# A change to a kernel

A Trainium2 kernel in Tile. Each change is traced through the code before it is run; then its result is given, and at the end why.

## The inputs

From the reference program:

~~~python
kernel_name = 'mk_seq_postln_d4_jaxref_r8_78e143'
~~~

The reference program's inputs, by name, type and shape:

~~~text
L0_attn_x: float32 [1, 1024, 256]
L0_attn_Wq: float32 [256, 2048]
L0_attn_Wk: float32 [256, 512]
L0_attn_Wv: float32 [256, 512]
L0_attn_Wo: float32 [2048, 256]
L0_attn_lam: float32 [16]
L0_ffn_Wr: float32 [256, 8]
L0_ffn_Wg: float32 [8, 256, 256]
L0_ffn_Wu: float32 [8, 256, 256]
L0_ffn_Wd: float32 [8, 256, 256]
L1_attn_Wq: float32 [256, 2048]
L1_attn_bq: float32 [2048]
L1_attn_Wk: float32 [256, 2048]
L1_attn_bk: float32 [2048]
L1_attn_Wv: float32 [256, 2048]
L1_attn_bv: float32 [2048]
L1_attn_Wo: float32 [2048, 256]
L1_attn_bo: float32 [256]
L1_ffn_w_gate_up: float32 [2048, 256]
L1_ffn_w_proj: float32 [256, 1024]
L2_attn_W_qkv: float32 [768, 256]
L2_attn_W_proj: float32 [256, 256]
L2_ffn_gate_W_packed: int32 [2048, 128]
L2_ffn_gate_scales: float32 [2048, 8]
L2_ffn_up_W_packed: int32 [2048, 128]
L2_ffn_up_scales: float32 [2048, 8]
L2_ffn_down_W_packed: int32 [256, 1024]
L2_ffn_down_scales: float32 [256, 64]
L3_attn_Wq: float32 [2048, 256]
L3_attn_Wk: float32 [512, 256]
L3_attn_Wv: float32 [512, 256]
L3_attn_Wo: float32 [256, 2048]
L3_attn_q_scale: float32 [128]
L3_attn_k_scale: float32 [128]
L3_ffn_router_w: float32 [64, 256]
L3_ffn_gate_up_proj: float32 [64, 128, 256]
L3_ffn_down_proj: float32 [64, 256, 64]
L3_ffn_shared_gate_w: float32 [64, 256]
L3_ffn_shared_up_w: float32 [64, 256]
L3_ffn_shared_down_w: float32 [256, 64]
L3_ffn_shared_expert_gate_w: float32 [1, 256]
~~~

## The kernel

This version passes the check below. Parts that the changes do not touch are left out, as marked.

~~~python
import math
from contextlib import ExitStack, contextmanager
import ml_dtypes
import numpy as np
import concourse.bass as bass
import concourse.tile as tile
from concourse import mybir
from concourse._compat import with_exitstack
from concourse.masks import make_causal_mask, make_identity
F32 = mybir.dt.float32
BF16 = mybir.dt.bfloat16
I32 = mybir.dt.int32
# ... lines 13 to 16 left out
P = 128
T = 1024
NT = T // P
D = 256
NC = D // P
HALF = 512
PAD = 64
NEG = -1e30
LN_EPS = 1e-5
class Kit:
    def __init__(self, ctx, tc):
        self.tc, self.nc = tc, tc.nc
        self.count = 0
        sizes = {
            "const": 1, "state": 1, "w": 10, "st": 16,
        }
        self.pools = {
            n: ctx.enter_context(tc.tile_pool(name=n, bufs=b)) for n, b in sizes.items()
        }
        self.constants()
    @contextmanager
    def scope(self, wide=2, **sizes):
        sizes = sizes or dict(q=5, k=5, v=12, pt=3, p4=4, ot=6, t2=8)
        with ExitStack() as ctx:
            for n, b in sizes.items():
                self.pools[n] = ctx.enter_context(
                    self.tc.tile_pool(name=f"{n}_{self.count}", bufs=b, reuse_waits="tile")
# ... lines 44 to 52 left out
    def tile(self, pool, shape, dtype=F32, tag=None, bufs=None):
        self.count += 1
        tag = tag or pool
        return self.pools[pool].tile(
            list(shape), dtype, tag=tag, name=f"{tag}_{self.count}", bufs=bufs
        )
    def wide(self):
        return self.tile("wide", [P, 2 * HALF])
    def bank(self):
        return self.tile("bank", [P, HALF])
    def weights(self, shape, source):
        t = self.tile("w", shape)
        self.nc.sync.dma_start(out=t, in_=source)
        return t
    def constants(self):
        nc = self.nc
        def const(tag, shape, dtype=F32):
            return self.tile("const", shape, dtype, tag)
        self.ident = const("ident", [P, P])
# ... lines 72 to 76 left out
        for h in range(2):
            rows = slice(h * 64, h * 64 + 64)
            nc.gpsimd.memset(mask, 0.0)
            for first in range(2):
                sides = ((h * 64 - 1, 1, -1), (PAD - h * 64, -1, 1))
                for base, step, mult in ((-PAD, 1, 0),) if first else sides:
# ... lines 83 to 86 left out
                for b in range(2):
                    if first == 0:
                        nc.gpsimd.tensor_copy(self.near[rows, b], mask[rows])
                    if first == 0 or b == 0:
                        nc.gpsimd.tensor_copy(self.near_first[rows, b], mask[rows])
        self.same = const("same", [P, P], BF16)
        for h in (0, 64):
            rows = slice(h, h + 64)
            nc.gpsimd.tensor_copy(
                self.same[rows].rearrange("p (a n) -> p a n", a=2),
                self.ident[rows, rows].unsqueeze(1).to_broadcast([64, 2, 64]),
            )
        self.ones = const("ones", [P, 1])
        nc.gpsimd.memset(self.ones, 1.0)
        self.blocks = const("blocks", [P, P], BF16)
        nc.gpsimd.memset(self.blocks, 0.0)
        for h in (0, 64):
            nc.gpsimd.memset(self.blocks[h : h + 64, h : h + 64], 1.0)
        iota = const("iota_i", [P, 8], I32)
        nc.gpsimd.iota(iota, pattern=[[1, 8]], base=0, channel_multiplier=0)
        self.iota8 = const("iota", [P, 8])
        nc.gpsimd.tensor_copy(self.iota8, iota)
        self.eps = {}
        for e in (LN_EPS, float(np.finfo(np.float32).eps), 1e-6, 128e-6):
            self.eps[e] = const(f"eps{len(self.eps)}", [P, 1])
            nc.gpsimd.memset(self.eps[e], e)
# ... lines 113 to 118 stand in the diff
        for c in range(NC):
            self.nc.tensor.matmul(
                out, lhsT=weight(c), rhs=self.xcols(c, lo, n), start=c == 0, stop=c == NC - 1
            )
    def project_rows(self, out, weight, lo, n=P):
        for c in range(NC):
            self.nc.tensor.matmul(
                out, lhsT=self.xcols(c, lo, n), rhs=weight(c), start=c == 0, stop=c == NC - 1
            )
    def transpose_x(self, split=False):
        for t in range(0, NT, 2):
            ps = self.bank()
            for c in range(NC):
                for i in range(2):
                    at = (c * 2 + i) * P
                    cols = slice(c, D, 2) if split else slice(c * P, (c + 1) * P)
                    self.nc.tensor.transpose(
                        ps[:, at : at + P], self.x[:, t + i, cols], self.ident
                    )
            self.nc.vector.tensor_copy(
                self.xT[:, :, PAD + t * P : PAD + (t + 2) * P],
                ps.rearrange("p (c n) -> p c n", c=NC),
            )
    def layernorm(self):
        nc = self.nc
        stats = self.tile("st", [P, NT, 2])
        for t in range(NT):
            six = self.tile("st", [P, 6])
            nc.vector.bn_stats(six, self.x[:, t, :])
            nc.vector.bn_aggr(stats[:, t, :], six)
        rstd = self.rsqrt(stats[:, :, 1], NT, LN_EPS)
        for t in range(NT):
            nc.vector.tensor_scalar(
# ... lines 152 to 171 stand in the diff
            top = low
        probs = self.tile("p4", [P, 2 * HALF])
        nc.scalar.activation(
# ... lines 175 to 183 stand in the diff
            ps = self.bank()
            for i in range(n):
                self.nc.tensor.transpose(
                    ps[:, i * P : (i + 1) * P],
                    probs[:, (lo + i) * P : (lo + i + 1) * P], self.ident,
                )
            self.nc.scalar.copy(
                pts[lo // 4][:, :n, slot * P : (slot + 1) * P],
                ps[:, : n * P].rearrange("p (b q) -> p b q", b=n),
            )
    def scores(self, query, key, n):
        s = self.wide()
        for lo in range(0, n, HALF):
            m = min(HALF, n - lo)
            self.nc.tensor.matmul(
# ... lines 199 to 218 stand in the diff
        for i, (size, gate, up, down, more) in enumerate(chunks):
            for half in range(2):
                g, u = self.bank()[:size], self.bank()[:size]
                self.project(g, gate, half * HALF, HALF)
                self.project(u, up, half * HALF, HALF)
                h = hidden(g, u, half, more)
                for m in range(NC):
                    nc.tensor.matmul(
                        acc[m][:, half * HALF : (half + 1) * HALF],
                        lhsT=down[:, m * P : (m + 1) * P], rhs=h,
                        start=i == 0, stop=i == count - 1,
                    )
        return acc
    def add_ffn(self, acc, scale=None):
        nc = self.nc
        yT = []
        for m in range(NC):
            y = self.tile("p4", [P, T])
            for half in range(2):
                cols = slice(half * HALF, (half + 1) * HALF)
                (nc.scalar.copy if half else nc.vector.tensor_copy)(y[:, cols], acc[m][:, cols])
            yT.append(y)
        for t in range(NT):
            ps = self.bank()[:, :D]
            for m in range(NC):
                nc.tensor.transpose(
                    ps[:, m * P : (m + 1) * P], yT[m][:, t * P : (t + 1) * P], self.ident
                )
            if scale is None:
                self.add_rows(t, ps)
            else:
                nc.vector.scalar_tensor_tensor(
                    self.x[:, t, :], ps, scale[:, t : t + 1], self.x[:, t, :],
                    ALU.mult, ALU.add,
                )
    def transpose_comb(self, parts, n):
        combT = self.tile("w", [3 * n, T], BF16)
        for half in range(2):
            ps = self.bank()[: 3 * n]
            for i in range(4):
                self.nc.tensor.transpose(
                    ps[:, i * P : (i + 1) * P],
                    parts[:, half * 4 + i].rearrange("p s e -> p (s e)"), self.ident,
# ... lines 262 to 264 left out
    def split3(self, parts, x, shape):
        nc = self.nc
        short = self.tile("st", shape, BF16, tag="short", bufs=2)
        for i in range(2):
            nc.vector.tensor_copy(short, x)
            nc.vector.tensor_copy(parts[i], short)
            nc.vector.tensor_tensor(parts[2], x, short, ALU.subtract)
            x = parts[2]
    def selector(self, n):
        t = self.tile("st", [3 * n, n], BF16, tag=f"select{n}", bufs=1)
        for i in range(3):
            cols = self.ident[: 3 * n, i * n : (i + 1) * n]
            if i == 0:
                self.nc.gpsimd.tensor_copy(t, cols)
# ... lines 279 to 284 stand in the diff
    wk, wq, wo = [None] * 2, [None] * 4, [None] * 4
    def load_keys(i):
        wk[i] = k.weights(
            [P, NC, 512],
            a["L0_attn_Wk"][:, i * 512 : (i + 1) * 512].rearrange("(c p) f -> p c f", p=P),
        )
    def load(g):
        cols = slice(g * 512, (g + 1) * 512)
        wq[g] = k.weights(
            [P, NC, 512], a["L0_attn_Wq"][:, cols].rearrange("(c p) f -> p c f", p=P)
        )
        wo[g] = k.weights(
            [P, 4, D], a["L0_attn_Wo"][cols, :].rearrange("(h p) m -> p h m", p=P)
        )
# ... lines 299 to 301 left out
    load(0)
    wv = k.weights([P, NC, 512], a["L0_attn_Wv"].rearrange("(c p) f -> p c f", p=P))
    lam = k.tile("rope", [P, 4, 2], tag="lam", bufs=1)
    for pair in range(2):
        nc.sync.dma_start(
            out=lam[pair * 64 : pair * 64 + 64],
            in_=a["L0_attn_lam"].rearrange("(g p r) -> g p r", g=4, p=2)[:, pair, :]
            .unsqueeze(0).to_broadcast([64, 4, 2]),
# ... lines 310 to 312 left out
    load(1)
    def rotated(weight, half, first, second, scale):
        parts = []
        for i in range(2):
            ps = k.bank()
            k.project(ps, lambda c: weight(i, c), half * HALF, HALF)
# ... lines 319 to 332 left out
    keys, queries = {}, {}
    def operands(g, half):
        if half == 0:
            keys[g] = [k.tile("k", [P, PAD + T]) for _ in range(2)]
            for kt in keys[g]:
                nc.gpsimd.memset(kt[:, :PAD], 0.0)
        cols = slice(PAD + half * HALF, PAD + (half + 1) * HALF)
# ... lines 340 to 343 left out
        queries[g, half] = [k.tile("q", [P, 8, 2, 64]) for _ in range(2)]
# ... lines 345 to 350 left out
    def make_values(t):
        vt = k.tile("v", [P, 512])
        ps = k.bank()
        k.project_rows(ps, lambda c: wv[:, c, :], t * P)
        nc.scalar.copy(vt, ps)
        odd.append(vt)
        vt = k.tile("v", [P, 512])
        if t == 0:
            nc.gpsimd.memset(vt[:64], 0.0)
        else:
            nc.sync.dma_start(out=vt[:64], in_=odd[t - 1][64:])
        nc.sync.dma_start(out=vt[64:], in_=odd[t][:64])
        even.append(vt)
    runs = [(g, half) for g in range(4) for half in range(2)]
    for _ in operands(*runs[0]):
        pass
    diffs = {}
    units = [(g, t) for g in range(4) for t in range(NT)]
    ahead = iter(())
    for i in range(len(units) + 2):
        if i < len(units):
            g, t = units[i]
            if t % 4 == 0:
                for _ in ahead:
                    pass
                at = i // 4 + 1
# ... lines 377 to 387 left out
def attn0_probs(k, t, g, queries, keys, lam):
    nc = k.nc
    sc = k.wide()
    for r in range(2):
        rows = slice(r * 64, r * 64 + 64)
# ... lines 393 to 398 left out
    sc = sc.rearrange("p (r f b n) -> p r f b n", r=2, f=2, b=2)
    for f in range(2):
        for b in range(2):
            for r in range(2):
                rows = slice(r * 64, r * 64 + 64)
# ... lines 404 to 409 left out
    st = k.tile("st", [P, 5, 8])
    top, total = st[:, 0, :], st[:, 1, :]
# ... lines 412 to 415 left out
    for r in range(2):
        for f in range(2):
            for b in range(2):
                at = r * 4 + f * 2 + b
                nc.scalar.activation(
                    e[:, r, f, b, :], sc[:, r, f, b, :], AF.Exp, bias=top[:, at : at + 1],
                    accum_out=total[:, at : at + 1],
                )
    by = total.rearrange("p (r f b) -> p r f b", r=2, f=2)
    factor, sums, norm = (st[:, 2 + i, :4].rearrange("p (r b) -> p r b", r=2) for i in range(3))
# ... lines 426 to 441 left out
    norm = st[:, 4, :4]
# ... lines 443 to 446 left out
def attn0_values(k, t, g, four, values, wo):
    nc = k.nc
    ps = k.bank()
    for i in range(4):
        nc.tensor.transpose(ps[:, i * P : (i + 1) * P], four[:, i, :], k.ident)
    pt = k.tile("pt", [P, 2, 2, P])
# ... lines 453 to 460 left out
    oT = k.tile("ot", [P, 4, 2, 64])
# ... lines 462 to 471 left out
def project_heads(k, b, oT, wo):
    y = k.bank()[:, :D]
    for h in range(4):
        k.nc.tensor.matmul(
            y, lhsT=oT[:, h * P : (h + 1) * P], rhs=wo[:, h, :], start=h == 0, stop=h == 3
        )
    k.add_rows(b, y)
def ffn0(k, a):
    nc = k.nc
    wr = k.weights([P, NC, 8], a["L0_ffn_Wr"].rearrange("(c p) e -> p c e", p=P))
    ps = k.bank()[:, : NT * 8].rearrange("p (t e) -> p t e", t=NT)
    for t in range(NT):
        k.project_rows(ps[:, t, :], lambda c: wr[:, c, :], t * P)
    logits, top, comb, other = (
        t.rearrange("p (t e) -> p t e", t=NT)
        for t in (k.tile("st", [P, NT * 8], tag="route", bufs=6) for _ in range(4))
    )
    nc.vector.tensor_copy(logits, ps)
    which = k.tile("st", [P, NT * 8], U32, tag="route", bufs=6)
# ... lines 491 to 494 left out
    st = k.tile("st", [P, 4, NT], tag="route", bufs=6)
# ... lines 496 to 511 left out
    parts = k.tile("t2", [P, NT, 3, 8])
# ... lines 513 to 515 left out
    def chunks():
        wd = None
        for e in range(8):
            gu = k.tile("w", [P, 2, NC, 256])
            for i, n in enumerate(("L0_ffn_Wg", "L0_ffn_Wu")):
                nc.sync.dma_start(out=gu[:, i], in_=a[n][e].rearrange("(c p) f -> p c f", p=P))
            if e % 2 == 0:
                rows = a["L0_ffn_Wd"][e : e + 2]
                wd = k.weights([P, 4, D], rows.rearrange("e (i p) h -> p (e i) h", p=P))
            for i in range(2):
                cols = slice(i * P, (i + 1) * P)
                yield (
                    P, lambda c, w=gu, s=cols: w[:, 0, c, s], lambda c, w=gu, s=cols: w[:, 1, c, s],
                    wd[:, (e % 2) * 2 + i, :], e,
                )
    def hidden(g, u, half, e):
        by = spread(k, select[:, e : e + 1].to_broadcast([24, P]), combT, half)
        s, h = k.tile("t2", [P, HALF]), k.tile("t2", [P, HALF])
        nc.scalar.activation(s, g, AF.Silu)
        nc.vector.scalar_tensor_tensor(h, s, 7.0, u, ALU.min, ALU.mult)
        nc.vector.tensor_tensor(h, by, h, ALU.mult)
        return h
    k.add_ffn(k.ffn(chunks(), 16, hidden))
def spread(k, select, combT, half):
    by = k.bank()[: select.shape[1]]
    k.nc.tensor.matmul(
        by, lhsT=select, rhs=combT[:, half * HALF : (half + 1) * HALF], start=True, stop=True
    )
    return by
def attn1(k, a):
    nc = k.nc
    scale = 1.0 / math.sqrt(128)
# ... lines 548 to 624 stand in the diff
    nc.sync.dma_start(out=raw, in_=source)
    raw = raw if len(shape) == 2 else raw.rearrange("p a b -> p (a b)")
    w, size, mean, wide = (k.tile("t2", [P, HALF], BF16, tag="t1", bufs=4) for _ in range(4))
    nc.vector.tensor_copy(w, raw)
    nc.scalar.activation(size, w, AF.Abs)
    ps = k.bank()
    nc.tensor.matmul(ps, lhsT=k.blocks, rhs=size, start=True, stop=True)
    least = float(ml_dtypes.bfloat16(1e-8))
    nc.vector.tensor_scalar(mean, ps, 1.0 / 64, least, ALU.mult, ALU.max)
    limit, above, below = (k.tile("t2", [P, HALF]) for _ in range(3))
    nc.vector.tensor_scalar(limit, mean, 257.0 / 512, None, ALU.mult)
# ... lines 636 to 640 left out
    nc.gpsimd.tensor_tensor(wide, w, wide, ALU.add)
    nc.gpsimd.tensor_copy(out, wide)
def ffn1(k, a):
    nc = k.nc
    squares = k.tile("p4", [P, T])
    def chunks():
        for j in range(2):
            gate, up = (k.tile("w", [P, NC, 512]) for _ in range(2))
            for i, w in ((0, gate), (2, up)):
                cols = slice((i + j) * 512, (i + j + 1) * 512)
                for c in range(NC):
                    rows = a["L1_ffn_w_gate_up"][c * P : (c + 1) * P, cols]
                    ternary(k, rows, [P, 512], w[:, c, :])
            down = k.tile("w", [P, 4, D])
            for i in range(0, 4, 2):
                rows = a["L1_ffn_w_proj"][(4 * j + i) * P : (4 * j + i + 2) * P, :]
                ternary(
                    k, rows.rearrange("(n p) h -> p n h", p=P), [P, 2, D],
                    down[:, i : i + 2, :].rearrange("p n h -> p (n h)"),
                )
            for i in range(4):
                cols = slice(i * P, (i + 1) * P)
# ... lines 663 to 666 left out
    def hidden(g, u, half, i):
        s, h = (k.tile("t2", [P, HALF]) for _ in range(2))
        nc.scalar.activation(s, g, AF.Silu)
        nc.vector.tensor_tensor(h, s, u, ALU.mult)
        cols = squares[:, half * HALF : (half + 1) * HALF]
        if i == 0:
            nc.gpsimd.tensor_tensor(cols, h, h, ALU.mult)
        else:
            sq = k.tile("t2", [P, HALF])
# ... lines 676 to 679 left out
    ps = k.bank()[:, :NT]
# ... lines 681 to 685 left out
    norm = k.rsqrt(ps, NT, float(np.finfo(np.float32).eps), 1.0 / 1024)
    k.add_ffn(acc, norm)
def attn2(k, a):
    nc = k.nc
    wq, wk = (
# ... lines 691 to 693 left out
    wv = k.weights([P, NC, D], a["L2_attn_Wv"].rearrange("(c p) f -> p c f", p=P))
    wo = k.weights([P, 4, D], a["L2_attn_W_proj"].rearrange("(h p) m -> p h m", p=P))
    mark = k.tile("const", [P, 1], tag="mark")
    nc.vector.tensor_reduce(mark, k.ident[:, 16::32], axis=AX.X, op=ALU.add)
    pick = k.tile("const", [P, P], tag="pick")
# ... lines 699 to 702 left out
    tops = [k.tile("const", [P, 4, P], tag=f"tops{i}") for i in range(2)]
    for t in tops:
        nc.gpsimd.memset(t, 0.0)
    queries, keys, values = [], [], []
    for ch in range(4):
        cols = slice(ch * P, (ch + 1) * P)
        qt, kt = k.tile("q", [P, T]), k.tile("k", [P, T])
# ... lines 710 to 720 left out
    for t in range(NT):
        vt = k.tile("v", [P, 16, 32])
        nc.gpsimd.memset(vt[:, :, 16:], 0.0)
        nc.gpsimd.memset(vt[:, :, 16:17], 1.0)
        ps = k.bank()[:, :D]
# ... lines 726 to 728 left out
    def rows(j):
        return slice(32 * j, 32 * j + 32)
    def maxima(ch, half, top):
        for s in range(4):
            b = 4 * half + s
            to = [top[:, s, pair * 64 + 16 : pair * 64 + 64 : 32] for pair in range(2)]
            st = k.tile("st", [P, 2, 2, 2]) if half else None
            for i, lo in enumerate((0, HALF)[: half + 1]):
                n = min(HALF, (b + 1) * P - lo)
                for pair in (1, 0):
                    part = st[:, pair, i, :] if half else to[pair]
                    sc = k.wide().rearrange("p (j n) -> p j n", j=2)
# ... lines 741 to 757 left out
        ps = k.bank()
        for s in range(4):
            nc.tensor.transpose(ps[:, s * P : (s + 1) * P], top[:, s, :], k.ident)
        cols = queries[ch][:, half * HALF : (half + 1) * HALF]
        nc.vector.tensor_tensor(cols, cols, ps, ALU.add)
        yield
    def attend(ch, half, out):
        def apply(b, pt):
            lo = max(0, b - 4 * half) * P
            for j in range(4):
                at = (4 * ch + j) * 32
                nc.tensor.matmul(
                    out[rows(j), lo:], lhsT=values[b][:, at : at + 32], rhs=pt[:, j, lo:],
                    start=b == 0, stop=b == 4 * half + 3,
                )
        before = None
        for b in range(4 * half + 4):
            diag = b - 4 * half
            lo = max(0, diag) * P
            pt = k.tile("pt", [P, 4, HALF])
            for pair in range(2):
                sc = k.wide().rearrange("p (j n) -> p j n", j=2)
                for i in range(2):
                    j = 2 * pair + i
                    nc.tensor.matmul(
                        sc[:, i, lo:], lhsT=keys[ch][rows(j), b * P : (b + 1) * P],
                        rhs=queries[ch][rows(j), half * HALF + lo : (half + 1) * HALF],
                        start=True, stop=True,
                    )
                two = pt[:, 2 * pair : 2 * pair + 2, :]
                nc.scalar.activation(two[:, :, lo:], sc[:, :, lo:], AF.Exp)
                if diag >= 0:
                    part = two[:, :, lo : lo + P]
                    nc.gpsimd.affine_select(
                        out=part, in_=part, compare_op=ALU.is_ge, fill=0.0, base=0,
                        pattern=[[0, 2], [1, P]], channel_multiplier=-1,
                    )
                yield
            if before:
                apply(*before)
            before = b, pt
        apply(*before)
    def finish(ch, half, out, outs):
        sums = k.tile("ot", [P, HALF])
        nc.scalar.copy(sums, out)
        ps = k.bank()
        nc.tensor.matmul(ps, lhsT=pick, rhs=sums, start=True, stop=True)
        inv = k.tile("t2", [P, HALF])
        nc.vector.reciprocal(inv, ps)
        nc.gpsimd.tensor_tensor(sums, sums, inv, ALU.mult)
        outs.append(sums)
        if ch < 3:
            return
        for s in range(4):
            y = k.bank()[:, :D]
            for i in range(4):
                nc.tensor.matmul(
                    y, lhsT=outs[i][:, s * P : (s + 1) * P], rhs=wo[:, i, :],
                    start=i == 0, stop=i == 3,
                )
            k.add_rows(4 * half + s, y)
    units = [(ch, half) for half in range(2) for ch in range(4)]
    outs = {0: [], 1: []}
    for _ in maxima(*units[0], tops[0]):
        pass
    for i, (ch, half) in enumerate(units):
        ahead = maxima(*units[i + 1], tops[(i + 1) % 2]) if i + 1 < len(units) else iter(())
        out = k.bank()
        for _ in attend(ch, half, out):
            next(ahead, None)
        for _ in ahead:
# ... lines 829 to 832 left out
    by = k.tile("t2", [P, HALF])
    nc.vector.tensor_scalar(by, scales, -0.25, None, ALU.mult)
    for i in range(2):
        c, s = (k.tile("t2", [P, HALF], I32) for _ in range(2))
        v, signed = (k.tile("t2", [P, HALF]) for _ in range(2))
# ... lines 838 to 849 left out
def ffn2(k, a):
    nc = k.nc
    def chunks():
        for j in range(4):
            cols = slice(j * 512, (j + 1) * 512)
            tiles = []
            for n in ("gate", "up"):
                packed = k.tile("t2", [P, HALF], I32)
                nc.sync.dma_start(out=packed, in_=a[f"L2_ffn_{n}_W_packed"][:, cols])
                scales = k.tile("t2", [P, HALF])
# ... lines 860 to 866 left out
            packed = k.tile("t2", [P, 2, D], I32)
# ... lines 868 to 873 left out
            scales = k.tile("t2", [P, 2, D])
            for n in range(2):
                rows = a["L2_ffn_down_scales"][(2 * j + n) * 8 : (2 * j + n + 1) * 8, :]
                nc.sync.dma_start(
                    out=scales[:, n, :], in_=rows.unsqueeze(1).to_broadcast([8, 16, D])
# ... lines 879 to 884 left out
            for n in range(2):
                for i in range(2):
                    units = slice(n * 256 + i, (n + 1) * 256, 2)
                    yield (
                        P, lambda c, w=tiles[0], s=units: w[:, c, s],
                        lambda c, w=tiles[1], s=units: w[:, c, s], down[:, i, n, :], None,
                    )
    def hidden(g, u, half, more):
        t, h = (k.tile("t2", [P, HALF]) for _ in range(2))
        nc.scalar.activation(t, g, AF.Square)
        nc.vector.tensor_scalar(t, t, 0.044715, 1.0, ALU.mult, ALU.add)
        nc.vector.tensor_tensor(t, g, t, ALU.mult)
        nc.scalar.activation(t, t, AF.Tanh, scale=0.7978845608028654)
        nc.vector.scalar_tensor_tensor(h, t, 1.0, g, ALU.add, ALU.mult)
        nc.vector.scalar_tensor_tensor(h, h, 0.5, u, ALU.mult, ALU.mult)
        return h
    k.add_ffn(k.ffn(chunks(), 16, hidden))
def attn3(k, a):
    nc = k.nc
    qs, ks = (k.tile("const", [P, 1], tag=n) for n in ("qs", "ks"))
    nc.sync.dma_start(out=qs, in_=a["L3_attn_q_scale"])
    nc.sync.dma_start(out=ks, in_=a["L3_attn_k_scale"])
    wk, wv = (
# ... lines 908 to 995 stand in the diff
    ws = k.tile("const", [P, NC], tag="ws")
    nc.sync.dma_start(out=ws, in_=a["L3_ffn_shared_expert_gate_w"])
    logits, gate = k.bank().rearrange("p (t e) -> p t e", t=NT), k.bank()[:, :NT]
    for t in range(NT):
        k.project_rows(logits[:, t, :], lambda c: wr[:, c, :], t * P)
    for t in range(NT):
        k.project_rows(gate[:, t : t + 1], lambda c: ws[:, c : c + 1], t * P)
    st = k.tile("st", [P, 3, NT])
    low, total, inv = (st[:, i, :] for i in range(3))
    probs, rest = (k.tile("t2", [P, NT, 64]) for _ in range(2))
    comb = k.tile("p4", [P, NT, 2, 33])
    shape = [P, NT, 64]
    nc.vector.tensor_reduce(low, logits, axis=AX.X, op=ALU.max, negate=True)
    nc.vector.tensor_tensor(probs, logits, low.unsqueeze(2).to_broadcast(shape), ALU.add)
    nc.scalar.activation(probs, probs, AF.Exp)
    nc.vector.tensor_reduce(total, probs, axis=AX.X, op=ALU.add)
    nc.vector.reciprocal(inv, total)
    nc.vector.tensor_tensor(probs, probs, inv.unsqueeze(2).to_broadcast(shape), ALU.mult)
    for t in range(NT):
        top = k.tile("st", [P, 8])
        nc.vector.max(top, probs[:, t, :])
        nc.vector.match_replace(rest[:, t, :], top, probs[:, t, :], 0.0)
    nc.vector.tensor_tensor(probs, probs, rest, ALU.subtract)
    nc.vector.tensor_reduce(total, probs, axis=AX.X, op=ALU.add)
    nc.vector.reciprocal(inv, total)
    nc.vector.tensor_tensor(
        comb[:, :, :, :32], probs.rearrange("p t (g e) -> p t g e", g=2),
        inv.unsqueeze(2).unsqueeze(3).to_broadcast([P, NT, 2, 32]), ALU.mult,
# ... lines 1024 to 1028 left out
        parts = k.tile("p4", [P, NT, 3, 33])
# ... lines 1030 to 1032 left out
    def chunks():
        gu = wd = None
        for p in range(32):
            if p % 2 == 0:
                gu = k.weights(
                    [P, NC, 512],
# ... lines 1039 to 1042 left out
            if p % 4 == 0:
                wd = k.weights([P, 4, D], a["L3_ffn_down"][:, p * D : (p + 4) * D])
            at = (p % 2) * 256
            yield (
                P, lambda c, w=gu, s=slice(at, at + P): w[:, c, s],
                lambda c, w=gu, s=slice(at + P, at + 2 * P): w[:, c, s], wd[:, p % 4, :], p,
            )
        gu = k.weights([P, NC, P], a["L3_ffn_shared_gate_up"].rearrange("(c p) f -> p c f", p=P))
        wd = k.weights([64, D], a["L3_ffn_shared_down"])
        yield (64, lambda c: gu[:, c, :64], lambda c: gu[:, c, 64:], wd, 32)
    chosen = [None]
    def hidden(g, u, half, p):
        n = g.shape[0]
        group, at = (1, 32) if n == 64 else (p // 16, p % 16 * 2)
        if half == 0:
            chosen[0] = k.tile("t2", [99, n], BF16, tag="t1", bufs=4)
            nc.gpsimd.tensor_copy(
                chosen[0].rearrange("r (e u) -> r e u", u=64),
                select[:, at : at + n // 64].unsqueeze(2).to_broadcast([99, n // 64, 64]),
            )
        by = spread(k, chosen[0], combT[group], half)
        s, h = (k.tile("t2", [P, HALF])[:n] for _ in range(2))
        nc.scalar.activation(s, g, AF.Silu)
        nc.vector.tensor_tensor(h, s, u, ALU.mult)
        nc.vector.tensor_tensor(h, by, h, ALU.mult)
        return h
    k.add_ffn(k.ffn(chunks(), 33, hidden))
STAGES = (attn0, ffn0, attn1, ffn1, attn2, ffn2, attn3, ffn3)
# ... lines 1071 to 1077 stand in the diff
    k = Kit(ctx, tc)
    nc = tc.nc
    nc.sync.dma_start(out=k.x, in_=a["L0_attn_x"].rearrange("(t p) d -> p t d", p=P))
    for stage in STAGES:
        with k.scope(**SCOPES.get(stage, {})):
            k.transpose_x(split=stage is ffn2)
            stage(k, a)
            k.layernorm()
    nc.sync.dma_start(out=out.rearrange("(t p) d -> p t d", p=P), in_=k.x)
def rope_tables():
    inv = (1.0 / 10000.0 ** (np.arange(0, 128, 2, dtype=np.float32) / np.float32(128))).astype(
        np.float32
    )
    angle = inv[:, None] * np.arange(T, dtype=np.float32)[None, :]
    cos, sin = np.cos(angle).astype(np.float32), np.sin(angle).astype(np.float32)
    return np.concatenate([cos, cos]), np.concatenate([sin, sin])
def laid_out(inputs):
    a = {n: np.asarray(v) for n, v in inputs.items()}
    a["L0_attn_x"] = a["L0_attn_x"].reshape(T, D)
    a["rope_cos"], a["rope_sin"] = rope_tables()
    wq = a["L0_attn_Wq"].reshape(D, 8, 2, 2, 64)
    a["L0_attn_Wq"] = wq.transpose(0, 1, 3, 2, 4).reshape(D, 2048)
    wk = a["L0_attn_Wk"].reshape(D, 4, 2, 1, 64)
    a["L0_attn_Wk"] = np.broadcast_to(wk, (D, 4, 2, 2, 64)).reshape(D, 1024)
    for n in ("bq", "bk"):
        a[f"L1_attn_{n}"] = a[f"L1_attn_{n}"].reshape(16, P).T
    for n in ("w_gate_up", "w_proj"):
        a[f"L1_ffn_{n}"] = a[f"L1_ffn_{n}"].T
    qkv = a.pop("L2_attn_W_qkv")
    for i, n in enumerate(("Wq", "Wk", "Wv")):
        a[f"L2_attn_{n}"] = qkv[i * D : (i + 1) * D].T
# ... lines 1109 to 1147 left out
~~~

## The check

Each version is built for the chip and then run in the instruction-level simulator with its race detector on. The run must end, and the outputs must be finite and agree with the reference within bounds. A version can fail by a data race, a semaphore race, a deadlock, NaN or inf, wrong values, a read of memory that it has not written, or a refusal by the build. The simulator fills memory that was never written with NaN and refuses most reads of bytes that still belong to an earlier tile. Tile gives a tile its slot at its first write; tiles of one tag take their slots in the order in which the code first writes them, while other ready work may be reordered; a deadlock over slots is found when the kernel is built.

## Change 1, to the kernel above

~~~diff
--- before.py
+++ after.py
@@ -113,6 +113,9 @@
         self.x = self.tile("state", [P, NT, D], tag="x")
         self.xT = self.tile("state", [P, NC, PAD + T], tag="xT")
         nc.gpsimd.memset(self.xT[:, :, :PAD], 0.0)
+    def in_order(self):
+        e = mybir.EngineType
+        return self.tc.manual_schedule(engines={e.PE, e.Activation, e.DVE, e.Pool})
     def xcols(self, c, lo, n):
         return self.xT[:, c, PAD + lo : PAD + lo + n]
     def project(self, out, weight, lo, n):
@@ -152,20 +155,20 @@
                 self.x[:, t, :], self.x[:, t, :], stats[:, t, 0:1], rstd[:, t : t + 1],
                 ALU.subtract, ALU.mult,
             )
-    def rsqrt(self, v, n, eps, scale=1.0):
-        r = self.tile("st", [P, n])
+    def rsqrt(self, v, n, eps, scale=1.0, tag=None):
+        r = self.tile("st", [P, n], tag=tag, bufs=tag and 4)
         self.nc.scalar.activation(r, v, AF.Sqrt, bias=self.eps[eps], scale=scale)
         self.nc.vector.reciprocal(r, r)
         return r
     def add_rows(self, t, y):
         self.nc.vector.tensor_tensor(self.x[:, t, :], y, self.x[:, t, :], ALU.add)
-    def softmax(self, scores, n, scale=None):
+    def exp_scores(self, scores, n, scale=None):
         nc = self.nc
         nc.vector.tensor_tensor(
             scores[:, n - P : n], scores[:, n - P : n], self.causal, ALU.add
         )
-        st = self.tile("st", [P, 4])
-        top, total, inv, low = (st[:, i : i + 1] for i in range(4))
+        st = self.tile("st", [P, 3])
+        top, total, low = (st[:, i : i + 1] for i in range(3))
         nc.vector.tensor_reduce(top, scores[:, :n], axis=AX.X, op=ALU.max, negate=True)
         if scale is not None:
             nc.vector.tensor_tensor(low, top, scale, ALU.mult)
@@ -175,9 +178,10 @@
             probs[:, :n], scores[:, :n], AF.Exp, bias=top,
             scale=1.0 if scale is None else scale, accum_out=total,
         )
-        nc.vector.reciprocal(inv, total)
-        nc.gpsimd.tensor_scalar(probs[:, :n], probs[:, :n], inv, 1.0, ALU.mult, ALU.mult)
-        return probs
+        return probs, total
+    def norm_probs(self, probs, n, total):
+        self.nc.vector.reciprocal(total, total)
+        self.nc.gpsimd.tensor_scalar(probs[:, :n], probs[:, :n], total, 1.0, ALU.mult, ALU.mult)
     def transpose_probs(self, probs, blocks, pts, slot):
         for lo in range(0, blocks, 4):
             n = min(4, blocks - lo)
@@ -199,20 +203,6 @@
                 s[:, lo : lo + m], lhsT=query, rhs=key(lo, m), start=True, stop=True
             )
         return s
-    def attend_queries(self, out, half, query, key, value):
-        first = 4 * half
-        pts = [self.tile("pt", [P, 4, HALF]) for _ in range(half + 1)]
-        for s in range(4):
-            blocks = first + s + 1
-            sc = self.scores(query(first + s), key, blocks * P)
-            probs = self.softmax(sc, blocks * P)
-            self.transpose_probs(probs, blocks, pts, s)
-        for b in range(first + 4):
-            lo = max(0, b - first) * P
-            self.nc.tensor.matmul(
-                out[:, lo:], lhsT=value(b), rhs=pts[b // 4][:, b % 4, lo:],
-                start=b == 0, stop=b == first + 3,
-            )
     def ffn(self, chunks, count, hidden):
         nc = self.nc
         acc = [self.wide() for _ in range(NC)]
@@ -279,6 +269,37 @@
             else:
                 self.nc.gpsimd.tensor_tensor(t, t, cols, ALU.add)
         return t
+class Pipe:
+    def __init__(self, k):
+        self.k, self.first, self.second, self.rest, self.queued = k, None, None, [], []
+    def unit(self, query, key, blocks, pts, slot, scale=None):
+        self.advance((query, key, blocks, pts, slot, scale))
+    def then(self, steps):
+        self.queued.append([3, steps])
+    def advance(self, new=None):
+        k = self.k
+        if self.first:
+            k.norm_probs(*self.first[:3])
+        if new:
+            query, key, blocks, pts, slot, scale = new
+            sc = k.scores(query, key, blocks * P)
+        if self.second:
+            probs, n, _, pts_, slot_ = self.second
+            k.transpose_probs(probs, n // P, pts_, slot_)
+        self.second = self.first
+        self.first = None
+        if new:
+            probs, inv = k.exp_scores(sc, blocks * P, scale)
+            self.first = (probs, blocks * P, inv, pts, slot)
+        for q in self.queued:
+            q[0] -= 1
+        while self.queued and self.queued[0][0] <= 0:
+            self.rest.append(self.queued.pop(0)[1])
+        while self.rest and next(self.rest[0], self) is self:
+            self.rest.pop(0)
+    def finish(self):
+        while self.first or self.second or self.queued or self.rest:
+            self.advance()
 def attn0(k, a):
     nc = k.nc
     table = k.tile("rope", [P, 2, T])
@@ -548,77 +569,123 @@
     bq, bk = (k.tile("const", [P, 16], tag=n) for n in ("bq", "bk"))
     nc.sync.dma_start(out=bq, in_=a["L1_attn_bq"])
     nc.sync.dma_start(out=bk, in_=a["L1_attn_bk"])
-    wq = [
-        k.weights(
-            [P, NC, 512],
-            a["L1_attn_Wq"][:, i * 512 : (i + 1) * 512].rearrange("(c p) f -> p c f", p=P),
-        )
-        for i in range(4)
-    ]
-    bo = k.tile("t2", [P, D])
-    nc.sync.dma_start(out=bo, in_=a["L1_attn_bo"].unsqueeze(0).to_broadcast([P, D]))
-    for g in range(4):
+    wq, ws, queries, keys, values = [], {}, {}, {}, {}
+    def load(g):
         cols = slice(g * 512, (g + 1) * 512)
         wk, wv = (
             k.weights([P, NC, 512], a[n][:, cols].rearrange("(c p) f -> p c f", p=P))
             for n in ("L1_attn_Wk", "L1_attn_Wv")
         )
         wo = k.weights([P, 4, D], a["L1_attn_Wo"][cols, :].rearrange("(h p) m -> p h m", p=P))
-        bv = k.tile("t2", [P, 512])
+        bv = k.tile("bv", [P, 512])
         nc.sync.dma_start(out=bv, in_=a["L1_attn_bv"][cols].unsqueeze(0).to_broadcast([P, 512]))
-        queries = [k.tile("q", [P, T]) for _ in range(4)]
-        for j in range(16):
-            ps = k.bank()[:, :256]
-            k.project(
-                ps, lambda c: wq[j // 4][:, c, (j % 4) * P : (j % 4 + 1) * P], g * 256, 256
-            )
+        ws[g] = wk, wv, wo, bv
+    for i in range(4):
+        wq.append(
+            k.weights(
+                [P, NC, 512],
+                a["L1_attn_Wq"][:, i * 512 : (i + 1) * 512].rearrange("(c p) f -> p c f", p=P),
+            )
+        )
+    load(0)
+    bo = k.tile("bv", [P, D], tag="bo", bufs=1)
+    nc.sync.dma_start(out=bo, in_=a["L1_attn_bo"].unsqueeze(0).to_broadcast([P, D]))
+    def make_queries(g, j):
+        if j == 0:
+            queries[g] = k.tile("q", [P, 4, T])
+        ps = k.bank()[:, :256]
+        k.project(ps, lambda c: wq[j // 4][:, c, (j % 4) * P : (j % 4 + 1) * P], g * 256, 256)
+        nc.vector.tensor_scalar(
+            queries[g].rearrange("p h (t j) -> p h t j", j=16)[:, :, :, j],
+            ps.rearrange("p (h t) -> p h t", h=4), bq[:, j : j + 1], scale, ALU.add, ALU.mult,
+        )
+    def make_keys(g, h, half):
+        if half == 0:
+            keys[g, h] = k.tile("k", [P, T])
+        ps, at = k.bank(), 4 * g + h
+        k.project(ps, lambda c: ws[g][0][:, c, h * P : (h + 1) * P], half * HALF, HALF)
+        nc.scalar.activation(
+            keys[g, h][:, half * HALF : (half + 1) * HALF], ps, AF.Identity,
+            bias=bk[:, at : at + 1],
+        )
+    def make_values(g, t):
+        vt = values[g, t] = k.tile("v", [P, 512])
+        ps = k.bank()
+        k.project_rows(ps, lambda c: ws[g][1][:, c, :], t * P)
+        nc.vector.tensor_tensor(vt, ps, ws[g][3], ALU.add)
+    pieces = []
+    for g in range(4):
+        pieces += [(make_queries, g, j) for j in range(16)]
+        pieces += [(make_keys, g, 0, 0)]
+        pieces += [(make_values, g, t) for t in range(4)]
+        pieces += [(make_keys, g, 0, 1)]
+        pieces += [(make_keys, g, h, half) for h in (1, 2, 3) for half in range(2)]
+        pieces += [(make_values, g, t) for t in range(4, 8)]
+    done = set()
+    def project_next():
+        piece = pieces.pop(0)
+        piece[0](*piece[1:])
+        done.add(piece)
+    def ensure(*piece):
+        while piece not in done:
+            project_next()
+    units = [(g, h, half, s) for g in range(4) for h in range(4) for half in range(2) for s in range(4)]
+    outs = {}
+    def add_up(g, half):
+        for s in range(4):
+            y = k.bank()[:, :D]
             for h in range(4):
-                nc.vector.tensor_scalar(
-                    queries[h].rearrange("p (t j) -> p t j", j=16)[:, :, j],
-                    ps[:, h * 64 : (h + 1) * 64], bq[:, j : j + 1], scale, ALU.add, ALU.mult,
-                )
-        keys = []
-        for h in range(4):
-            kt = k.tile("k", [P, T])
-            at = 4 * g + h
-            for half in range(2):
-                ps = k.bank()
-                k.project(ps, lambda c: wk[:, c, h * P : (h + 1) * P], half * HALF, HALF)
-                nc.scalar.activation(
-                    kt[:, half * HALF : (half + 1) * HALF], ps, AF.Identity,
-                    bias=bk[:, at : at + 1],
-                )
-            keys.append(kt)
-        values = []
-        for t in range(NT):
-            vt = k.tile("v", [P, 512])
-            ps = k.bank()
-            k.project_rows(ps, lambda c: wv[:, c, :], t * P)
-            nc.vector.tensor_tensor(vt, ps, bv, ALU.add)
-            values.append(vt)
-        for half in range(2):
-            outs = []
-            for h in range(4):
-                ps = k.bank()
-                k.attend_queries(
-                    ps, half,
-                    lambda b: queries[h][:, b * P : (b + 1) * P],
-                    lambda lo, n: keys[h][:, lo : lo + n],
-                    lambda b: values[b][:, h * P : (h + 1) * P],
-                )
-                oT = k.tile("ot", [P, HALF])
-                nc.vector.tensor_copy(oT, ps)
-                outs.append(oT)
-            for s in range(4):
-                y = k.bank()[:, :D]
-                for h in range(4):
-                    nc.tensor.matmul(
-                        y, lhsT=outs[h][:, s * P : (s + 1) * P], rhs=wo[:, h, :],
-                        start=h == 0, stop=h == 3,
-                    )
-                k.add_rows(4 * half + s, y)
-                if g == 0:
-                    k.add_rows(4 * half + s, bo)
+                nc.tensor.matmul(
+                    y, lhsT=outs[g, h, half][:, s * P : (s + 1) * P], rhs=ws[g][2][:, h, :],
+                    start=h == 0, stop=h == 3,
+                )
+            k.add_rows(4 * half + s, y)
+            if g == 0:
+                k.add_rows(4 * half + s, bo)
+            if s % 2:
+                yield
+    def attend(g, h, half, pts):
+        out = k.bank()
+        for b in range(4 * half + 4):
+            lo = max(0, b - 4 * half) * P
+            nc.tensor.matmul(
+                out[:, lo:], lhsT=values[g, b][:, h * P : (h + 1) * P],
+                rhs=pts[b // 4][:, b % 4, lo:], start=b == 0, stop=b == 4 * half + 3,
+            )
+            if b % 2:
+                yield
+        oT = outs[g, h, half] = k.tile("ot", [P, HALF])
+        nc.vector.tensor_copy(oT, out)
+        if h == 3:
+            yield from add_up(g, half)
+    with k.in_order():
+        pipe = Pipe(k)
+        for g, h, half, s in units:
+            if (h, half, s) == (0, 0, 1) and g < 3:
+                load(g + 1)
+            if s == 0:
+                ensure(make_queries, g, 15)
+                ensure(make_keys, g, h, half)
+                pts = [k.tile("pt", [P, 4, HALF]) for _ in range(half + 1)]
+            blocks = 4 * half + s + 1
+            pipe.unit(
+                queries[g][:, h, (blocks - 1) * P : blocks * P],
+                lambda lo, n: keys[g, h][:, lo : lo + n], blocks, pts, s,
+            )
+            for _ in range(2):
+                if not pieces or pieces[0][1] > g + 1:
+                    break
+                mine = pieces[0][1] == g
+                if pieces[0][0] is make_values and pieces[0][2] >= 4 and g:
+                    if not mine or (h, half) == (0, 0):
+                        break
+                project_next()
+                if not mine:
+                    break
+            if s == 3:
+                ensure(make_values, g, 4 * half + 3)
+                pipe.then(attend(g, h, half, pts))
+        pipe.finish()
 def ternary(k, source, shape, out):
     nc = k.nc
     raw = k.tile("t2", shape)
@@ -908,88 +975,136 @@
         k.weights([P, NC, 512], a[n].rearrange("(c p) f -> p c f", p=P))
         for n in ("L3_attn_Wk", "L3_attn_Wv")
     )
-    raw = [k.tile("pt", [P, 4, 512]) for _ in range(2)]
-    total = k.tile("st", [P, 32])
-    for t in range(NT):
+    ws = {}
+    def load(g):
+        cols = slice(g * 512, (g + 1) * 512)
+        wq = k.weights(
+            [P, NC, 512], a["L3_attn_Wq"][:, cols].rearrange("(c p) f -> p c f", p=P)
+        )
+        ws[g] = wq, k.weights(
+            [P, 4, D], a["L3_attn_Wo"][cols, :].rearrange("(h p) m -> p h m", p=P)
+        )
+    load(0)
+    ones = k.tile("const", [P, 32], tag="ones32")
+    nc.gpsimd.memset(ones, 1.0)
+    raw, total, keys, values, queries, factors = {}, {}, {}, {}, {}, {}
+    def make_rows(t):
+        half = t // 4
+        if t % 4 == 0:
+            raw[half], total[half] = k.tile("raw", [P, 4, 512]), k.tile("st", [P, 16])
         ps = k.bank()
         k.project_rows(ps, lambda c: wk[:, c, :], t * P)
-        rows = raw[t // 4][:, t % 4, :]
+        rows = raw[half][:, t % 4, :]
         nc.vector.tensor_copy(rows, ps)
-        waste = k.tile("t2", [P, P])
+        waste = k.tile("t2", [P, P], tag="waste", bufs=2)
         for h in range(4):
             nc.scalar.activation(
-                waste, ps[:, h * P : (h + 1) * P], AF.Square,
-                accum_out=total[:, t * 4 + h : t * 4 + h + 1],
-            )
-    norm = k.rsqrt(total, 32, 1e-6, 1.0 / 128)
-    for i in range(2):
-        heads = raw[i].rearrange("p t (h d) -> p (t h) d", h=4)
-        nc.vector.tensor_tensor(
-            heads, heads, norm[:, i * 16 : (i + 1) * 16].unsqueeze(2).to_broadcast([P, 16, P]),
-            ALU.mult,
-        )
-    keys = []
-    for h in range(4):
-        kt = k.tile("k", [P, T])
-        for i in range(2):
-            ps = k.bank()
-            for t in range(4):
-                nc.tensor.transpose(
-                    ps[:, t * P : (t + 1) * P], raw[i][:, t, h * P : (h + 1) * P], k.ident
-                )
-            nc.scalar.activation(kt[:, i * HALF : (i + 1) * HALF], ps, AF.Copy, scale=ks)
-        keys.append(kt)
-    values = []
-    for t in range(NT):
-        vt = k.tile("v", [P, 512])
+                waste, rows[:, h * P : (h + 1) * P], AF.Square,
+                accum_out=total[half][:, t % 4 * 4 + h : t % 4 * 4 + h + 1],
+            )
+    def norm_rows(half):
+        norm = k.rsqrt(total[half], 16, 1e-6, 1.0 / 128)
+        heads = raw[half].rearrange("p t (h d) -> p (t h) d", h=4)
+        nc.gpsimd.tensor_tensor(
+            heads, heads, norm.unsqueeze(2).to_broadcast([P, 16, P]), ALU.mult
+        )
+    def make_keys(half, h):
+        if half == 0:
+            keys[h] = k.tile("k", [P, T])
+        ps = k.bank()
+        for t in range(4):
+            nc.tensor.transpose(
+                ps[:, t * P : (t + 1) * P], raw[half][:, t, h * P : (h + 1) * P], k.ident
+            )
+        nc.scalar.activation(
+            keys[h][:, half * HALF : (half + 1) * HALF], ps, AF.Copy, scale=ks
+        )
+    def make_values(t):
+        vt = values[t] = k.tile("v", [P, 512])
         ps = k.bank()
         k.project_rows(ps, lambda c: wv[:, c, :], t * P)
         nc.vector.tensor_copy(vt, ps)
-        values.append(vt)
-    for g in range(4):
-        cols = slice(g * 512, (g + 1) * 512)
-        wq = k.weights(
-            [P, NC, 512], a["L3_attn_Wq"][:, cols].rearrange("(c p) f -> p c f", p=P)
-        )
-        wo = k.weights([P, 4, D], a["L3_attn_Wo"][cols, :].rearrange("(h p) m -> p h m", p=P))
-        queries = []
-        sums = k.bank()[:, :32]
+    squares = {}
+    def make_queries(g, half, h):
+        qt = queries[g, half, h] = k.tile("q", [P, HALF])
+        ps = k.bank()
+        k.project(ps, lambda c: ws[g][0][:, c, h * P : (h + 1) * P], half * HALF, HALF)
+        nc.vector.tensor_scalar(qt, ps, qs, None, ALU.mult)
+        squares[h] = k.tile("t2", [P, HALF])
+        nc.scalar.activation(squares[h], ps, AF.Square)
+    def make_factors(g, half):
+        ps = k.bank()
         for h in range(4):
-            qt = k.tile("q", [P, T])
-            for half in range(2):
-                ps = k.bank()
-                k.project(ps, lambda c: wq[:, c, h * P : (h + 1) * P], half * HALF, HALF)
-                sq = k.tile("t2", [P, HALF])
-                nc.scalar.activation(sq, ps, AF.Square)
-                nc.vector.tensor_scalar(
-                    qt[:, half * HALF : (half + 1) * HALF], ps, qs, None, ALU.mult
-                )
-                for s in range(4):
-                    at = (half * 4 + s) * 4 + h
-                    nc.tensor.matmul(
-                        sums[:, at : at + 1], lhsT=sq[:, s * P : (s + 1) * P], rhs=k.ones,
-                        start=True, stop=True,
+            nc.tensor.matmul(
+                ps[32 * h : 32 * h + 32], lhsT=ones, rhs=squares[h], start=True, stop=True
+            )
+        sums = k.tile("t2", [P, HALF], tag="sums", bufs=1)
+        nc.scalar.copy(sums, ps)
+        ps = k.bank()
+        for s in range(4):
+            nc.tensor.transpose(
+                ps[:, s * P : (s + 1) * P], sums[:, s * P : (s + 1) * P], k.ident
+            )
+        factors[g, half] = k.rsqrt(ps[:, ::32], 16, 128e-6, tag="factor")
+    pieces = [(make_rows, t) for t in range(4)]
+    pieces += [(make_values, t) for t in range(4)]
+    pieces += [(norm_rows, 0)]
+    pieces += [(make_queries, 0, 0, h) for h in range(4)]
+    pieces += [(make_keys, 0, h) for h in range(4)]
+    pieces += [(make_factors, 0, 0)]
+    pieces += [(make_rows, t) for t in range(4, 8)] + [(norm_rows, 1)]
+    pieces += [(make_values, t) for t in range(4, 8)]
+    pieces += [(make_queries, 0, 1, h) for h in range(4)]
+    pieces += [(make_keys, 1, h) for h in range(4)]
+    pieces += [(make_factors, 0, 1)]
+    for g in range(1, 4):
+        for half in range(2):
+            pieces += [(make_queries, g, half, h) for h in range(4)] + [(make_factors, g, half)]
+    done = set()
+    def project_next():
+        piece = pieces.pop(0)
+        piece[0](*piece[1:])
+        done.add(piece)
+    def ensure(*piece):
+        while piece not in done:
+            project_next()
+    def attend(g, b, pts):
+        out = k.bank()
+        for i in range(b + 1):
+            nc.tensor.matmul(
+                out, lhsT=values[i][:, g * P : (g + 1) * P], rhs=pts[i // 4][:, i % 4, :],
+                start=i == 0, stop=i == b,
+            )
+            if i % 2:
+                yield
+        oT = k.tile("ot", [P, HALF])
+        nc.vector.tensor_copy(oT, out)
+        yield
+        project_heads(k, b, oT, ws[g][1])
+    with k.in_order():
+        pipe = Pipe(k)
+        count = 0
+        for g in range(4):
+            for b in range(NT):
+                if b == 1 and g < 3:
+                    load(g + 1)
+                ensure(make_factors, g, b // 4)
+                pts = [k.tile("pt", [P, 4, HALF]) for _ in range(b // 4 + 1)]
+                for h in range(4):
+                    pipe.unit(
+                        queries[g, b // 4, h][:, b % 4 * P : (b % 4 + 1) * P],
+                        lambda lo, n: keys[g][:, lo : lo + n], b + 1, pts, h,
+                        factors[g, b // 4][:, b % 4 * 4 + h : b % 4 * 4 + h + 1],
                     )
-            queries.append(qt)
-        factor = k.rsqrt(sums, 32, 128e-6)
-        for b in range(NT):
-            pts = [k.tile("pt", [P, 4, HALF]) for _ in range(b // 4 + 1)]
-            for h in range(4):
-                sc = k.scores(
-                    queries[h][:, b * P : (b + 1) * P],
-                    lambda lo, n: keys[g][:, lo : lo + n], (b + 1) * P,
-                )
-                probs = k.softmax(sc, (b + 1) * P, factor[:, b * 4 + h : b * 4 + h + 1])
-                k.transpose_probs(probs, b + 1, pts, h)
-            out = k.bank()
-            for i in range(b + 1):
-                nc.tensor.matmul(
-                    out, lhsT=values[i][:, g * P : (g + 1) * P], rhs=pts[i // 4][:, i % 4, :],
-                    start=i == 0, stop=i == b,
-                )
-            oT = k.tile("ot", [P, HALF])
-            nc.vector.tensor_copy(oT, out)
-            project_heads(k, b, oT, wo)
+                    count += 1
+                    late = pieces and pieces[0][0] in (make_queries, make_factors)
+                    if late and pieces[0][1] > 0:
+                        if count % 2 and b > 1 and pieces[0][1] <= g + 1:
+                            project_next()
+                    elif pieces:
+                        project_next()
+                pipe.then(attend(g, b, pts))
+        pipe.finish()
 def ffn3(k, a):
     nc = k.nc
     wr = k.weights([P, NC, 64], a["L3_ffn_router_w"].rearrange("(c p) e -> p c e", p=P))
@@ -1071,7 +1186,9 @@
 POOLS = dict(q=5, k=5, v=12, pt=3, p4=4, ot=6, t2=8)
 SCOPES = {
     attn0: dict(wide=2, rope=1, k=4, v=16, q=4, t=4, e=3, diff=4, pt=3, ot=3),
+    attn1: dict(q=2, k=5, v=12, pt=3, p4=3, ot=9, bv=2),
     attn2: dict(wide=3, **POOLS),
+    attn3: dict(q=12, k=4, v=8, pt=4, p4=3, ot=3, t2=4, raw=2),
 }
 @with_exitstack
 def four_layers(ctx: ExitStack, tc: tile.TileContext, a, out):
~~~

### Trace

1. The hunks, in order.
   - `in_order` asks for a manual schedule over PE, Activation, DVE and Pool.
   - `rsqrt` gains a `tag` (pool `st`, `bufs` 4).
   - `softmax` splits into `exp_scores` and `norm_probs`, with the reciprocal done in place in `total`.
   - `attend_queries` goes and `Pipe` comes.
   - `attn1` is rebuilt from pieces and units over tags `q`, `k`, `v`, `pt`, `p4`, `ot`, `bv`, `bo`, `w`.
   - `attn3` likewise, with `raw`, `waste`, `sums`, `factor`, `ones32`.
   - `SCOPES` gains two entries.

2. Removed names: are `softmax` or `attend_queries` still called? The printed lines of `attn0` and `attn2` use their own score code, and both rewritten stages use `Pipe`. `bufs=tag and 4` gives None without a tag, so `layernorm` and `ffn1` are unaffected. The body of `manual_schedule` is not printed; it is taken to keep program order on the four engines. The risk is then a tile whose first write waits for a release written later.

3. `Pipe.advance`, for unit n: norm(n-1), scores(n), transposes(n-2), exp(n), then one step of `rest`. probs(n-2) is last read before exp(n) writes, so two `p4` tiles are live out of 3. `sc` is written and read inside one advance, so `wide` is safe. `total` is written at n and read at n+1, within `st`'s 16. Pool reads and writes only `probs` and `total`, both SBUF, so the ban on GpSimd in PSUM is kept.

4. `then` queues `[3, steps]` after advance n; the count reaches 0 at n+3. Transposes of unit n ran at n+2, before that. `next(self.rest[0], self) is self` pops an exhausted generator and starts the next one in the same advance. `attend` takes `g, h, half, pts` as arguments, and the `key` lambda is called at once in `scores`, so nothing binds late.

5. `pt` in `attn1`, 3 slots. For h=0, half 0 (units 0-3) is written at 2-5 and read at 6-7. Half 1 (units 4-7) is first written at 6: 1+2 = 3. Its reads run at 10-13; the next half 0 is first written at 10: 2+1 = 3. The following half 1 is written at 14, after 13. At h=3 the generator is lengthened by `add_up`: counting its half-1 units as 4-7, it ends at 16, so the next half 0 reads at 16-17. The half 1 after that is first written at 14, when the old pair is already gone: 1+2 = 3. It closes with no slot to spare.

6. `k` (5) and `v` (12) in `attn1`. In g=0, 17 pieces are forced by `ensure`, then two per unit finish the group at unit 7, with one g=1 piece. Units 8-31 add 24, so 25 in all: 16 queries, keys(1,0) and values(1,0..3), then keys(1,1) and half of keys(1,2). Values: 8+4 = 12. keys(1,1) starts at unit 29, after keys(0,0)'s last read at unit 7; keys(1,2) at unit 31, after unit 15.

7. Does values(1,4) wait for a later reader? `(h, half) == (0, 0)` holds it until unit 36. attend(0,3,1) reads values(0,0..5) at 34-36, before the pieces of unit 36; two new tiles then, two more after 37 has read the rest. Closed. The middle group g=1 resumes g=2 pieces at 38 and issues 26 by 63; keys(2,1) at 60 follows keys(1,0)'s last read at 39.

8. `q` (2): `queries[2]` is first written at 38, after the last scores of g=0 at 31. `ot`: half 0's four are freed while h=3 runs, so at most 8 tiles plus one. `w`: 4 `wq` + 3 + 3 = 10. `load(2)` at unit 33 needs `wo` of g=0, read by `add_up` at 38-39. Could that DMA block PE? The sync queue holds only `wo(2)` and `bv(2)` there, and no PE work up to 39 needs either. No cycle.

9. `bank`, presumably 4 beside two `wide` pairs (that line is left out). One `attend` accumulator is held at a time, because only `rest[0]` runs; every other bank is written and evacuated inside its piece.

10. `attn3` start: `ensure(make_factors, 0, 0)` runs 18 pieces. Half 1's 18 follow one per unit, the last two forced at b=4, before `keys[0]` is read past column 512. `values[4]` is also in place before attend(0,4).

11. `q` (12), `attn3`. In g=0, b=4..7 makes 8 odd-count pieces: (1,0)×4, a factor, (1,1)×3; live 4+4+3 = 11. In g=1, b=2,3 makes 4 and b≥4 makes the rest of g=2: (1,1)+(2,0)+(2,1) = 12, after (1,0) died at b=3. In g=2, (3,0) at b=2,3 gives 12; (3,1) comes after b=3 released (2,0). `factor` stays at most 4. `squares` uses 4 `t2` slots, consumed by `make_factors` before the next queries.

12. `pt` (4), `attn3`: with b≥4 starting at unit n0, two tiles are first written at n0+2. The preceding two are read from n0+2 to at most n0+5, before the next write at n0+6. b=7 delays its successor by one advance, and b=0, with one matmul, recovers it. 2+2 = 4.

13. `make_factors`: `ps[32 * h : 32 * h + 32]` with `ones` [128,32] starts at 0/32/64/96, legal column positions by the Trainium skill's TensorE page. By its PSUM page `start` clears only the written quadrant, so the four outputs stay apart. After transposing, `ps[:, ::32]` gives column s·128+32h as index 4s+h, matching `b % 4 * 4 + h`. All 128 rows of `sums` are written.

14. Space in `attn1`, bytes per partition: q 32768, k 20480, v 24576, pt 24576, p4 12288, ot 18432, bv 4096, bo 1024 = 138240. The old stage used 135168, so the growth is 3072. With w 40960 and state 16896 it is 196096. `st` is about 5500 by its printed shapes. `const` is about 8300, of which the sizes of the left-out masks are assumed. That is near 209900, against about 208 KiB from the SBUF page. It fits by about 3 KB on partly unseen sizes. `attn3` sums to 136192 in its scope, less than `attn1`.

15. Other operands: `norm_rows` on Pool multiplies SBUF by an SBUF broadcast. `make_rows` squares from `rows`, written by the preceding copy and ordered by Tile. The query write is a 3-D strided SBUF output from one PSUM input. None is illegal.

16. No fault was found. The riskiest access is values(1,4) reusing a slot, closed by `if not mine or (h, half) == (0, 0)`; the `pt` counts are exact but close. What remains is the narrow space total and the unseen `manual_schedule`. The forecast is a pass.

Verdict before the run: it passes the check (chance of passing: 75 in 100).

### Result

The version passed the check. It also gave the right result on a Trainium2 chip.

## Why change 1 passed

A near version deadlocked:

~~~text
DeadlockException: Deadlock detected!
Tile pt_2708_10486 (needed by I-10556, InstTensorCopy from kernel.py::194) is waiting for a slot of tag 'pt' of pool 'pt_2509' (bufs=3); all of that tag's slots are held by pt_2679_10384, pt_2680_10385, pt_2707_10485.
Tile bank_2735_10584 (needed by I-10585, InstMatmult from kernel.py::190) is waiting for a slot of tag 'bank' of pool 'bank_2509' (bufs=4); all of that tag's slots are held by bank_2726_10553, bank_2729_10563, bank_2731_10567, bank_2734_10578.
If the tiles on a line above must be live at the same time, raise bufs= for their tag or give some of them another tag.
  line 1261, in kernel: with tile.TileContext(nc) as tc:
~~~

From that version to this one:

~~~diff
--- before.py
+++ after.py
@@ -1189,5 +1189,5 @@
     attn1: dict(q=2, k=5, v=12, pt=3, p4=3, ot=9, bv=2),
     attn2: dict(wide=3, **POOLS),
-    attn3: dict(q=12, k=4, v=8, pt=3, p4=3, ot=3, t2=4, raw=2),
+    attn3: dict(q=12, k=4, v=8, pt=4, p4=3, ot=3, t2=4, raw=2),
 }
 @with_exitstack
~~~

In `attn3` each `b` takes four units, and `Pipe.then` starts `attend` three advances after the last of them. For `b` of 4 and above, `for _ in range(b // 4 + 1)` makes two `pt` tiles, both first written when unit n0 is transposed, in advance n0+2. The attend of the previous `b` starts in that same advance, after the transposes, and reads on into later ones. From b=5 on, two old and two new tiles are live together: four, which `pt=4` supplies.

With `pt=3` the message shows this: `pt_2708` waits while `pt_2679`, `pt_2680` (likely the b=4 pair) and `pt_2707` hold all slots. The copy is stuck, so banks are not drained. A later matmul then waits for a `bank` slot with all four held, and the attend matmuls that would free the old pair likely stand behind it in PE's program order. That two-tag cycle is what the extra slot removes.

The rule, from the code and the message, is that slots must cover every tile live in the fixed order of `in_order` when the reads that would free a slot stand behind the write that waits. `attn1` keeps `pt=3` because its halves alternate one and two tiles, 1+2 = 3. This version passed the check and gave the right result on the chip.

The trace in hindsight. The forecast was right. Step 12 decided it: "2+2 = 4" is exactly the count that the near version lacked. Step 5's 1+2 = 3 for `attn1` also recounts.

Step 8's bound "at most 8 tiles plus one" holds but is loose: before `add_up(g, 0)` there are four half-0 and three half-1 outputs, 7 in all, and the half-0 four are freed before the last half-1 output.

Step 9's "presumably 4" rested on a left-out line; the message confirms `bufs=4`. Step 14 rested on assumed mask sizes; the pass settles that the build fits. Step 2 rested on the unprinted `manual_schedule`; the near version's deadlock fits its assumed program order.

To carry over. When a software pipeline under a fixed engine order delays the readers of a tile, count the old and new tiles live at the next first write, including every tile that one unit makes, and check whether an undrained PSUM tag can stop the engine that must do the freeing reads.
